# A change to a kernel

A Trainium2 kernel in raw Bass. Each change is traced through the code before it is run; then its result is given, and at the end why.

## The inputs

The reference program's inputs, by name, type and shape:

~~~text
x: float32 [100000, 128]
src: int32 [50000]
dst: int32 [50000]
edge_weight: float32 [50000]
L0_gnn_W: float32 [128, 128]
L0_gnn_b: float32 [128]
L1_gnn_W_self: float32 [128, 128]
L1_gnn_b_self: float32 [128]
L1_gnn_W_nei: float32 [128, 128]
L1_gnn_b_nei: float32 [128]
L2_gnn_W1: float32 [128, 128]
L2_gnn_W2: float32 [128, 128]
L3_gnn_Wg: float32 [256, 128]
L3_gnn_bg: float32 [128]
L3_gnn_Ws: float32 [128, 128]
L3_gnn_bs: float32 [128]
L3_gnn_Wr: float32 [128, 128]
L3_gnn_br: float32 [128]
~~~

## The kernel

This version passes the check below. Parts that the changes do not touch are left out, as marked.

~~~python
from contextlib import ExitStack
import numpy as np
import concourse.bass as bass
from concourse import mybir
F32 = mybir.dt.float32
BF16 = mybir.dt.bfloat16
F16 = mybir.dt.float16
I32 = mybir.dt.int32
ALU = mybir.AluOpType
ACT = mybir.ActivationFunctionType
AX = mybir.AxisListType
P = 128
NODES = 100000
EDGES = 50000
EPS = 1e-5
WIN = 160
NW = 4
BATCH = WIN * NW
NT = BATCH // P
BATCHES = -(-NODES // BATCH)
PADDED = BATCHES * BATCH
TAIL = NODES - (BATCHES - 1) * BATCH
CAP = 125
EROWS = EDGES // CAP
COLS = 400
HALO = CAP
SPAN = COLS + 2 * HALO
WINDOWS = 640
GROUPS = WINDOWS // P
HI = WINDOWS // 32
WUSED = BATCHES * NW
GROUP = 4
LAST_RANK = P
SLOTS = 4
ROW = P + 3
INV, NMEAN, NMI = P, P + 1, P + 2
PARAMS = 20
SRC, DST, LOC, DEG, EWT = 0, 4, 8, 12, 16
TILES = EDGES // CAP
TRASH = PADDED
SUM = P + 1
REC = 4
X_LATER = (2, 1, 1, 1)
STORE = (8, 7, 7, 5)
DVE_MSG = {1: 2, 2: 0}
NOWHERE = -4096.0
def settle(eng, moved):
    eng.sem_inc(moved, 1)
class Batch:
    def __init__(self, i, c):
        self.i, self.c = i, c
        self.n = SLOTS * i + c
        self.slot = c % SLOTS
        self.lap = i + c // SLOTS
    def back(self, k):
        return Batch(self.i, self.c - k)
    @property
    def before(self):
        return isinstance(self.n, int) and self.n < 0
    @property
    def real(self):
        return not isinstance(self.n, int) or 0 <= self.n < BATCHES
class Event:
    def __init__(self, sem, layers, moved):
        self.sem, self.layers, self.moved = sem, layers, moved
    def wait(self, eng, layer, b):
        if not b.before:
            base = BATCHES * sum(l < layer for l in self.layers)
            eng.wait_ge(self.sem, base + b.n + 1)
            if eng.engine == mybir.EngineType.SP and not isinstance(b.n, int):
                settle(eng, self.moved)
class Landed:
    def __init__(self, sems, per, moved):
        self.sems, self.per, self.moved = sems, per, moved
    def wait(self, eng, layer, b):
        if not b.before:
            laps = len(range(b.slot, BATCHES, SLOTS))
            base = sum(v for l, v in self.per.items() if l < layer) * laps
            eng.wait_ge(self.sems[b.slot], base + self.per[layer] * (b.lap + 1))
            if eng.engine == mybir.EngineType.SP and not isinstance(b.n, int):
                settle(eng, self.moved)
    def all(self, eng, layer):
        for s in range(SLOTS):
            last = Batch(0, range(s, BATCHES, SLOTS)[-1])
            last.slot, last.lap = s, last.n // SLOTS
            self.wait(eng, layer, last)
def steps(eng, depth, body):
    first = -(-depth // SLOTS) + 1
    last = (BATCHES - 1) // SLOTS
    for i in range(first):
        for u in range(SLOTS):
            body(Batch(i, u))
    with eng.Fori(first, last) as i:
        for u in range(SLOTS):
            body(Batch(i, u))
    for t in range(last * SLOTS, BATCHES + depth):
        body(Batch(t // SLOTS, t % SLOTS))
def build(nc, x, src, dst, edge_weight, W0, b0, W_self, b_self, W_nei, b_nei, W1, W2,
# ... lines 99 to 101 left out
    with ctx:
        def sem(name):
            return ctx.enter_context(nc.semaphore(name))
        def sb(name, shape, dt=F32, of=ctx):
            return of.enter_context(nc.sbuf_tensor(name, shape, dt))
        def dram(name, shape, dt=F32):
            return nc.dram_tensor(name, shape, dt, kind="Internal").ap()
# ... lines 109 to 113 left out
        ident = sb("ident", [P, P])
# ... lines 115 to 118 left out
        flag = sb("flag", [1, 1], I32)
# ... lines 120 to 139 left out
        def pre(name, shape, dt=F32):
            return sb(name, shape, dt, early)
        dst_halo = pre("dst_halo", [CAP, SPAN], I32)
# ... lines 143 to 160 left out
        ones_col = pre("ones_col", [P, 1])
# ... lines 162 to 187 left out
        r_later = pre("r_later", [CAP, CAP], F16)
        r_all = pre("r_all", [CAP, CAP], F16)
        swid = pre("swid", [CAP, COLS], I32)
        swid_i = pre("swid_i", [CAP, COLS], I32)
        swidf = pre("swidf", [CAP, COLS + 1])
        r_scrap = pre("r_scrap", [CAP, 2, WUSED], F16)
        rank = pre("rank", [CAP, GROUP])
        rank_max = pre("rank_max", [CAP, GROUP])
        rank_row = pre("rank_row", [CAP, GROUP])
        rank_win = pre("rank_win", [CAP, GROUP])
        aside = pre("aside", [CAP, GROUP])
        spare = pre("spare", [CAP, COLS])
        spill = pre("spill", [CAP, 1])
        place = pre("place", [CAP, 2, GROUP], I32)
        rec = pre("rec", [CAP, 2, GROUP, REC], I32)
        src_raw = pre("src_raw", [CAP, COLS], I32)
        ew_raw = pre("ew_raw", [CAP, COLS], I32)
# ... lines 205 to 208 left out
        records = pre("records", [CAP, COLS, REC], I32)
# ... lines 210 to 213 left out
        rows = sb("rows", [P, SLOTS, 2 * NW, ROW])
        xn = sb("xn", [P, SLOTS, NT, ROW])
        xo = sb("xo", [P, SLOTS, NT, ROW])
# ... lines 217 to 226 left out
        stat = sb("stat", [P, SLOTS, NT, 6])
# ... lines 228 to 246 left out
        ps_e = ctx.enter_context(nc.psum_tensor("ps_e", [P, 1024], F32))
        ps_t = ctx.enter_context(nc.psum_tensor("ps_t", [P, 1024], F32))
        ps_o = ctx.enter_context(nc.psum_tensor("ps_o", [P, 2, 1024], F32))
        joined = sem("joined")
        moved = sem("moved")
        ALL = (0, 1, 2, 3)
        def ev(name, layers=ALL):
            return Event(sem(name), [l for l in layers if l in ALL], moved)
        def landed(name, per):
            return Landed([sem(f"{name}{s}") for s in range(SLOTS)], {l: v for l, v in per.items() if l in ALL}, moved)
        ep_in = landed("ep_in", {l: 16 for l in ALL})
        gathered = landed("gathered", {0: 64, 1: 64, 2: 64, 3: 128})
        x_in = landed("x_in", {l: 16 for l in ALL})
        x_stored = landed("x_stored", {l: 16 for l in ALL})
        x_tail = sem("x_tail")
# ... lines 262 to 277 left out
        n_aggt = ev("n_aggt", (0, 1, 2))
# ... lines 279 to 282 left out
        n_mm = ev("n_mm")
        n_out = ev("n_out")
        n_stats = ev("n_stats", (0, 1, 2))
# ... lines 286 to 319 left out
        def join(eng, k):
            eng.drain().then_inc(joined, 1)
            eng.wait_ge(joined, 5 * k)
# ... lines 323 to 346 left out
        r_const = sem("r_const")
        r_empty = sem("r_empty")
        r_blank = sem("r_blank")
        r_records = sem("r_records")
        r_win = sem("r_win")
        r_mm = sem("r_mm")
        r_rank = sem("r_rank")
        r_step = sem("r_step")
        r_place = sem("r_place")
# ... lines 356 to 358 left out
        r_spill = sem("r_spill")
        r_spilled = sem("r_spilled")
        GROUPS_OF_TILES = TILES // GROUP
# ... lines 362 to 384 left out
            def body(i, u):
                pool.wait_ge(r_place, 2 * i + u + 1)
                pool.wait_ge(r_rec_in[u], 16 * i + 16)
                settle(pool, moved)
                for k in range(GROUP):
                    nc.gpsimd.indirect_dma_start(
                        by_src, bass.IndirectOffsetOnAxis(ap=place[:, u, k:k + 1], axis=0), rec[:, u, k, :], None
                    ).then_inc(r_out[u], 16)
# ... lines 393 to 396 left out
        def pe_rank(pe):
            def add(u, mat, q, start, stop):
                for a, b in ((0, 512), (512, WUSED)):
                    mm = pe.matmul(ps_o[0:CAP, u, a:b], mat[:], is_win[:, q, a:b], start=start, stop=stop,
                                   skip_group_check=True)
                return mm
            def body(t, c, first):
                pe.wait_ge(r_win, t + 1)
                if c > 1 or not first:
                    pe.wait_ge(r_rank, t - 1)
                    add(c % 2, r_later, (c - 2) % 4, False, False)
                if c > 0 or not first:
                    add(c % 2, r_all, (c - 1) % 4, first and c == 1, False)
                add(c % 2, r_earlier, c % 4, first and c == 0, True).then_inc(r_mm, 1)
            pe.wait_ge(r_const, 7)
            for c in range(4):
                body(c, c, True)
            with pe.Fori(1, TILES // 4) as i:
                for c in range(4):
                    body(4 * i + c, c, False)
        def dve_rank(dve):
            v = nc.vector
            def windows_of(t, c, first):
                if not first:
                    dve.wait_ge(r_mm, t - 1)
                v.tensor_scalar(is_win[:, c % 4, :], iota_w[:, 0:WUSED],
                                swidf[:, t:t + 1] if isinstance(t, int) else swidf[:, bass.ds(t, 1)], None,
                                ALU.is_equal).then_inc(r_win, 1)
            def take_rank(t, c):
                if not isinstance(t, int) or t > 1:
                    dve.wait_ge(r_rank, t - 1)
                dve.wait_ge(r_mm, t + 1)
                v.tensor_tensor_reduce(out=r_scrap[:, c % 2, :], in0=ps_o[0:CAP, c % 2, 0:WUSED], in1=is_win[:, c % 4, :],
                                       scale=1.0, scalar=0.0, op0=ALU.mult, op1=ALU.add,
                                       accum_out=rank[:, c % 4:c % 4 + 1]).then_inc(r_rank, 1)
            def place_a(g):
                dve.wait_ge(r_rank, GROUP * g + GROUP)
                v.tensor_tensor(rank_max[:], rank_max[:], rank[:], ALU.max).then_inc(r_step, 1)
                v.tensor_scalar(rank_row[:], rank[:], float(LAST_RANK), float(WINDOWS), ALU.min, ALU.mult
                                ).then_inc(r_step, 1)
                v.scalar_tensor_tensor(out=aside[:], in0=rank[:], scalar=float(LAST_RANK), in1=spare[:, own(g)],
                                       op0=ALU.is_ge, op1=ALU.mult).then_inc(r_step, 1)
            def place_b(g):
                dve.wait_ge(r_step, 4 * g + 3)
                v.tensor_tensor(rank_win[:], rank_row[:], swidf[:, own(g)], ALU.add).then_inc(r_step, 1)
            def place_c(g, u, i):
                if not isinstance(i, int) or i > 0:
                    dve.wait_ge(r_out[u], 16 * GROUP * i)
                dve.wait_ge(r_step, 4 * g + 4)
                v.tensor_tensor(place[:, u, :], rank_win[:], aside[:], ALU.add).then_inc(r_place, 1)
            def own(g):
                return slice(GROUP * g, GROUP * (g + 1)) if isinstance(g, int) else bass.ds(GROUP * g, GROUP)
            windows_of(0, 0, True)
            windows_of(1, 1, True)
            for t in range(1, 8):
                if t == 5:
                    place_b(0)
                take_rank(t - 1, t - 1)
                if t == 5:
                    place_c(0, 0, 0)
                windows_of(t + 1, t + 1, t < 3)
                if t == 4:
                    place_a(0)
            with dve.Fori(1, TILES // 8) as i:
                for c in range(8):
                    if c == 1:
                        place_b(2 * i - 1)
                    if c == 5:
                        place_b(2 * i)
                    if c == 0:
                        dve.wait_ge(r_place, 2 * i - 1)
                    if c == 4:
                        dve.wait_ge(r_place, 2 * i)
                    take_rank(8 * i + c - 1, (c - 1) % 8)
                    if c == 1:
                        place_c(2 * i - 1, 1, i - 1)
                    if c == 5:
                        place_c(2 * i, 0, i)
                    windows_of(8 * i + c + 1, c + 1, False)
                    if c == 0:
                        place_a(2 * i - 1)
                    if c == 4:
                        place_a(2 * i)
            take_rank(TILES - 1, TILES - 1)
            dve.wait_ge(r_place, GROUPS_OF_TILES - 1)
            place_a(GROUPS_OF_TILES - 1)
            place_b(GROUPS_OF_TILES - 1)
            place_c(GROUPS_OF_TILES - 1, 1, GROUPS_OF_TILES // 2 - 1)
        dst_rows = dst.rearrange("(p c) -> p c", c=COLS)
        edge_rows = [src.rearrange("(r c) -> r c", c=CAP), dst.rearrange("(r c) -> r c", c=CAP),
                     edge_weight.rearrange("(r c) -> r c", c=CAP), inv_dram.rearrange("(r c) -> r c", c=CAP)]
        def sp_prepare(sp):
            sp.dma_start(dst_halo[:, HALO:HALO + COLS], dst_rows).then_inc(p_dst[0], 16)
            sp.wait_ge(p_halo, 1)
            sp.dma_start(dst_halo[1:CAP, 0:HALO], dst_rows[0:CAP - 1, COLS - HALO:COLS]).then_inc(p_dst[1], 16)
            sp.dma_start(dst_halo[0:CAP - 1, HALO + COLS:SPAN], dst_rows[1:CAP, 0:HALO]).then_inc(p_dst[2], 16)
            sp.dma_start(src_raw[:], src.rearrange("(p c) -> p c", c=COLS)).then_inc(p_raw, 16)
            sp.dma_start(ew_raw[:], edge_weight.bitcast(I32).rearrange("(p c) -> p c", c=COLS)).then_inc(p_raw, 16)
            for k, w in enumerate((W0, W_self, W_nei)):
                sp.dma_start(w_raw[:, k, :], w).then_inc(p_w, 16)
# ... lines 497 to 567 left out
        def act_prepare(act):
            pass
        def pe_prepare(pe):
# ... lines 571 to 578 left out
            mm.then_inc(p_count, 1)
            pe.wait_ge(p_upto, 1)
            pe.matmul(ps_o[0:HI, 1, 0:1], rows_up[:], upto[:, 31:32], start=True, stop=True).then_inc(p_rank, 1)
            pe.wait_ge(p_upto, 2)
            pe.matmul(ps_e[0:1, 0:1], bad[:], ones_col[0:CAP, :], start=True, stop=False)
            pe.matmul(ps_e[0:1, 0:1], bad_hi[:], ones_col[0:HI, :], start=False, stop=False)
            for f in range(4):
                pe.wait_ge(p_tab, f + 1)
                if f:
                    pe.wait_ge(p_tabc, f)
                for q in range(GROUPS):
                    mm = pe.transpose(ps_t[0:CAP, q * P:(q + 1) * P], table[:, f, q, :], ident[:])
                mm.then_inc(p_tabt, 1)
            pe_rank(pe)
            pe.wait_ge(r_spill, 1)
            pe.matmul(ps_e[0:1, 0:1], spill[:], ones_col[0:CAP, :], start=False, stop=True).then_inc(r_spilled, 1)
        def dve_prepare(dve):
            v = nc.vector
            n = [0]
            def done(ins):
                n[0] += 1
                ins.then_inc(p_step, 1)
                dve.wait_ge(p_step, n[0])
            v.memset(dst_halo[:, 0:HALO], -1)
            v.memset(dst_halo[:, HALO + COLS:SPAN], 1 << 20).then_inc(p_halo, 1)
            v.memset(params_src[:], 0)
            v.memset(eps_col[:], EPS)
# ... lines 606 to 670 left out
            dve.wait_ge(p_rank, 1)
            v.tensor_copy(over[:, 0:1], ps_o[0:HI, 1, 0:1]).then_inc(p_upto, 1)
            dve.wait_ge(p_upto, 2)
            v.tensor_scalar(low[:], low[:], over[:, 0:1], None, ALU.add).then_inc(p_low, 1)
            dve.wait_ge(p_lowin, 16)
            done(v.tensor_scalar(row0[:], low_w[:], 1.0 / CAP, -(CAP // 2) / CAP, ALU.mult, ALU.add))
            done(v.tensor_scalar(row0f[:], row0[:], float(EROWS - 1), None, ALU.min))
            v.tensor_copy(row0[:], row0f[:])
            v.tensor_scalar(row1[:], row0f[:], 1.0, float(EROWS - 1), ALU.add, ALU.min).then_inc(p_rows, 1)
            done(v.scalar_tensor_tensor(out=start[:], in0=row0f[:], scalar=-float(CAP), in1=low_w[:],
                                        op0=ALU.mult, op1=ALU.add))
            for q in range(GROUPS):
                v.tensor_scalar(in0[:, q, :], iota_slot[:], start[:, q:q + 1], None, ALU.is_ge)
                v.tensor_scalar(in1[:, q, :], iota_slot[:], start[:, q:q + 1], None, ALU.is_lt)
            done(v.memset(dtab[:], 0.0))
            dve.wait_ge(p_fetch, 16 * 8 * GROUPS)
            for f in range(4):
                a = fetched_i[:, f] if f < 2 else fetched_f[:, f - 2]
                v.tensor_tensor(part[:, 0], a[:, 0], in0[:], ALU.mult)
                done(v.tensor_tensor(part[:, 1], a[:, 1], in1[:], ALU.mult))
                done(v.tensor_tensor(table[:, f], part[:, 0], part[:, 1], ALU.add))
                dve.sem_inc(p_tab, 1)
            to = params[:].bitcast(F32)
            wins = BATCHES * NW
            def column(tab, at):
                return tab[0:CAP, 0:BATCHES, at:at + NW]
            def windows(ap):
                return ap[0:CAP, 0:wins].rearrange("p (n k) -> p n k", k=NW)
# ... lines 699 to 709 left out
            done(v.memset(to[:, :, LOC:LOC + NW], NOWHERE))
            v.tensor_scalar(column(to, LOC), windows(dtab), NOWHERE, None, ALU.add)
            dve.wait_ge(p_tabt, 3)
            v.tensor_copy(column(to, EWT), windows(ps_t)).then_inc(p_tabc, 1)
            dve.wait_ge(p_tabt, 4)
            done(v.tensor_copy(column(to, DEG), windows(ps_t)))
            v.memset(rank_max[:], 0.0)
            v.memset(records[:], 0)
            done(v.tensor_scalar(swid[:], src_raw[:], 5, None, ALU.arith_shift_right))
            done(v.tensor_scalar(swid_i[:], swid[:], 0.2, -0.4, ALU.mult, ALU.add))
            v.memset(swidf[:, COLS:COLS + 1], -1.0)
            done(v.tensor_copy(swidf[:, 0:COLS], swid_i[:]))
            v.scalar_tensor_tensor(out=records[:].bitcast(F32)[:, :, 1], in0=swidf[:, 0:COLS], scalar=-float(WIN),
                                   in1=src_raw[:], op0=ALU.mult, op1=ALU.add)
            dve.wait_ge(r_const, 7)
            v.tensor_tensor(spare[:], spare[:], swidf[:, 0:COLS], ALU.subtract)
            v.tensor_copy(records[:, :, 0], dst_halo[:, HALO:HALO + COLS])
            done(v.tensor_copy(records[:, :, 2], ew_raw[:]))
            dve.sem_inc(r_records, 1)
            dve_rank(dve)
            done(v.tensor_reduce(spill[:], rank_max[:], AX.X, ALU.max))
            v.tensor_scalar(spill[:], spill[:], float(LAST_RANK), None, ALU.is_ge).then_inc(r_spill, 1)
            dve.wait_ge(r_spilled, 1)
            done(v.tensor_scalar(flag[:], ps_e[0:1, 0:1], 1.0, None, ALU.min))
            dve.wait_ge(r_table_in, 16)
            zeroed_rows = v.memset(rows[96:P], 0.0)
            done(zeroed_rows)
            by_window = src_table[:, 0:WUSED, :].rearrange("p (n k) d -> p n k d", k=NW)
            for f, at in enumerate((SRC, LOC, EWT)):
                last = v.tensor_copy(params_src[:, 0:BATCHES, at:at + NW], by_window[:, :, :, f])
            done(last)
        def node_rows(l, b, r=NT):
            return nodes[l][bass.ds(BATCH * b.n, r * P), :].rearrange("(r p) c -> p r c", p=P)
        def edge_params(b, at, n=NW):
            return ep[:, b.slot, at:at + n].bitcast(F32)
        def sp_layer(sp, l):
            store = STORE[l]
            width = P if l == 0 else ROW
            def body(t):
# ... lines 749 to 758 left out
                if b.real:
                    n_out.wait(sp, l, b.back(SLOTS))
                    if l:
                        n_norm.wait(sp, l, b.back(SLOTS))
                    if l == 0 and isinstance(b.n, int) and b.n == BATCHES - 1:
                        sp.dma_start(xn[:, b.slot, 0, 0:P], x[NODES - TAIL:NODES - TAIL + P, :]
                                     ).then_inc(x_in.sems[b.slot], 16)
                        sp.dma_start(xn[0:TAIL - P, b.slot, 1, 0:P], x[NODES - TAIL + P:NODES, :]
                                     ).then_inc(x_tail, 16)
                    else:
                        sp.dma_start(xn[:, b.slot, :, 0:width], node_rows(l, b)).then_inc(x_in.sems[b.slot], 16)
                b = t.back(store)
                if not b.real:
                    return
                if l < 3:
                    n_fin.wait(sp, l, b)
                    sp.dma_start(node_rows(l + 1, b), xo[:, b.slot]).then_inc(x_stored.sems[b.slot], 16)
                else:
                    n_out.wait(sp, l, b)
                    if isinstance(b.n, int) and b.n == BATCHES - 1:
                        sp.dma_start(out[NODES - TAIL:NODES - TAIL + P, :], xo[:, b.slot, 0, 0:P]
                                     ).then_inc(x_stored.sems[b.slot], 16)
                        sp.dma_start(out[NODES - TAIL + P:NODES, :], xo[0:TAIL - P, b.slot, 1, 0:P]
                                     ).then_inc(out_tail, 16)
                        sp.wait_ge(out_tail, 16)
                    else:
                        sp.dma_start(out[bass.ds(BATCH * b.n, BATCH), :].rearrange("(r p) c -> p r c", p=P),
                                     xo[:, b.slot, :, 0:P]).then_inc(x_stored.sems[b.slot], 16)
            steps(sp, store, body)
            x_stored.all(sp, l)
# ... lines 789 to 804 left out
                    ).then_inc(gathered.sems[b.slot], 16)
            steps(pool, 0, body)
        def add_update(dve, l, b):
            s = b.slot
            n_mm.wait(dve, l, b)
            x_in.wait(dve, l, b)
            if l == 0 and isinstance(b.n, int) and b.n == BATCHES - 1:
                dve.wait_ge(x_tail, 16)
            x_stored.wait(dve, l, b.back(SLOTS))
            if l == 1:
                nc.vector.scalar_tensor_tensor(out=xo[:, s, :, 0:P], in0=update(l, b), scalar=0.0,
                                               in1=xn[:, s, :, 0:P], op0=ALU.max, op1=ALU.add
                                               ).then_inc(n_out.sem, 1)
            else:
                nc.vector.tensor_tensor(xo[:, s, :, 0:P], update(l, b), xn[:, s, :, 0:P], ALU.add
                                        ).then_inc(n_out.sem, 1)
        def row_stats(dve, l, b):
            s = b.slot
            n_out.wait(dve, l, b)
            for r in range(NT):
                last = nc.vector.bn_stats(stat[:, s, r, :], xo[:, s, r, 0:P])
            last.then_inc(n_stats.sem, 1)
        def row_means(dve, l, b):
            s = b.slot
            n_stats.wait(dve, l, b)
            n_std.wait(dve, l, b.back(SLOTS))
            settle(dve, moved)
            for r in range(NT):
                last = nc.vector.bn_aggr(var[:, s, r, :], stat[:, s, r, :])
            last.then_inc(n_var.sem, 1)
        def update(l, b):
            return ps_o[:, 0 if l == 3 else b.c % 2, 0:BATCH].rearrange("p (r f) -> p r f", f=P)
        def row_inverses(dve, l, b):
            s = b.slot
            n_std.wait(dve, l, b)
            nc.vector.reciprocal(xo[:, s, :, INV], std[:, s, :]).then_inc(n_inv.sem, 1)
            nc.vector.tensor_scalar(xo[:, s, :, NMEAN], var[:, s, :, 0], -1.0, None, ALU.mult).then_inc(n_mean.sem, 1)
        def row_last(dve, l, b):
            s = b.slot
            n_inv.wait(dve, l, b)
            n_mean.wait(dve, l, b)
            nc.vector.tensor_tensor(xo[:, s, :, NMI], xo[:, s, :, NMEAN], xo[:, s, :, INV], ALU.mult
                                    ).then_inc(n_fin.sem, 1)
        def dve_layer(dve, l):
            v = nc.vector
            def body0(t):
# ... lines 851 to 863 left out
                if e.real:
# ... lines 865 to 871 left out
                    v.tensor_tensor(sel[:, s, 0:BATCH].rearrange("p (w j) -> p w j", w=NW), iota_win[:],
                                    edge_params(e, LOC).rearrange("p (w a) -> p w a", a=1)
                                    .to_broadcast([P, NW, WIN]), ALU.is_equal).then_inc(e_sel.sem, 1)
                    e_stats.wait(dve, l, e)
                    e_nmi.wait(dve, l, e.back(SLOTS))
                    e_std.wait(dve, l, e.back(SLOTS))
                    settle(dve, moved)
                    for w in range(NW):
                        last = v.bn_aggr(evar[:, s, w, :], estat[:, s, w, :])
                    last.then_inc(e_var.sem, 1)
                if old.real:
                    row_inverses(dve, l, old)
                if new.real:
                    add_update(dve, l, new)
                if old.real:
                    row_last(dve, l, old)
                if new.real:
                    row_stats(dve, l, new)
            def body12(t):
                new, summed, old, e, turned = t.back(4), t.back(5), t.back(6), t.back(2), t.back(3)
                if e.real:
                    s = e.slot
                    gathered.wait(dve, l, e)
                    ep_in.wait(dve, l, e)
                    v.tensor_tensor(scale[:, s, :], rows[:, s, 0:NW, INV], edge_params(e, DEG if l == 1 else EWT),
                                    ALU.mult).then_inc(e_scale.sem, 1)
                if summed.real:
                    row_means(dve, l, summed)
                if e.real:
                    e_agg.wait(dve, l, e.back(SLOTS))
                    for w in range(DVE_MSG[l]):
                        last = v.tensor_scalar(msg[:, s, w, :], rows[:, s, w, 0:P], rows[:, s, w, NMEAN:NMEAN + 1],
                                               0.0, ALU.add, ALU.max)
                    if l == 1:
                        last.then_inc(e_norm.sem, 1)
                    e_scale.wait(dve, l, e)
                    for w in range(NW):
                        last = v.tensor_scalar(sel[:, s, WIN * w:WIN * (w + 1)], iota_win[:, 0, :],
                                               edge_params(e, LOC + w, 1), scale[:, s, w:w + 1],
                                               ALU.is_equal, ALU.mult)
                    last.then_inc(e_sel.sem, 1)
                if new.real:
                    add_update(dve, l, new)
                if l == 2 and turned.real:
                    s = turned.slot
                    n_tr.wait(dve, l, turned)
                    n_aggt.wait(dve, l, turned)
                    n_mm.wait(dve, l, turned.back(SLOTS))
                    v.scalar_tensor_tensor(out=prod_t[:, s, :], in0=ps_t[:, 0:BATCH], scalar=0.0,
                                           in1=agg_t[:, s, :], op0=ALU.max, op1=ALU.mult).then_inc(n_prod.sem, 1)
                if old.real:
                    row_inverses(dve, l, old)
                if new.real:
                    row_stats(dve, l, new)
                if old.real:
                    row_last(dve, l, old)
# ... lines 928 to 953 left out
        def sums_psum(l, b):
            return ps_t if l == 0 and b.c % 2 else ps_e
        def act_layer(act, l):
            a = nc.scalar
            def new_std(b):
                n_var.wait(act, l, b)
                n_inv.wait(act, l, b.back(SLOTS))
                a.activation(std[:, b.slot, :], var[:, b.slot, :, 1], ACT.Sqrt, bias=eps_col[:]
                             ).then_inc(n_std.sem, 1)
            def normalise_nodes(b):
                s = b.slot
                x_in.wait(act, l, b)
                n_tr.wait(act, l, b.back(SLOTS))
                for r in range(NT):
                    last = a.activation(xh[:, s, r, :], xn[:, s, r, 0:P], ACT.Identity,
                                        bias=xn[:, s, r, NMI:NMI + 1], scale=xn[:, s, r, INV:INV + 1])
                last.then_inc(n_norm.sem, 1)
            def take_aggregate(b):
                s = b.slot
                e_agg.wait(act, l, b)
                n_mm.wait(act, l, b.back(SLOTS))
                a.copy(agg_t[:, s, :].rearrange("p (w j) -> p w j", w=NW),
                       sums_psum(l, b)[:].rearrange("p (w j) -> p w j", w=NW)[:, :, 0:WIN]).then_inc(n_aggt.sem, 1)
            def take_nodes(b):
                s = b.slot
                n_tr.wait(act, l, b)
                n_mm.wait(act, l, b.back(SLOTS))
                a.activation(h_t[:, s, :], ps_t[:, 0:BATCH], ACT.Relu).then_inc(n_ht.sem, 1)
            def body0(t):
# ... lines 983 to 986 left out
                    gathered.wait(act, l, b)
                    e_agg.wait(act, l, b.back(SLOTS))
                    for w in range(NW):
                        last = a.activation(msg[:, s, w, :], rows[:, s, w, 0:P], ACT.Relu,
                                            bias=enmi[:, s, w:w + 1], scale=einv[:, s, w:w + 1])
                    last.then_inc(e_norm.sem, 1)
                b = t.back(4)
                if b.real:
                    take_aggregate(b)
                b = t.back(6)
                if b.real:
                    new_std(b)
                b = t.back(2)
                if b.real:
                    e_var.wait(act, l, b)
                    e_inv.wait(act, l, b.back(SLOTS))
                    a.activation(estd[:, b.slot, :], evar[:, b.slot, :, 1], ACT.Sqrt, bias=eps_col[:]
                                 ).then_inc(e_std.sem, 1)
            def body12(t):
                b = t.back(4)
                if l == 1 and b.real:
                    take_nodes(b)
                b = t.back(2)
                if b.real:
                    s = b.slot
                    gathered.wait(act, l, b)
                    e_agg.wait(act, l, b.back(SLOTS))
                    for w in range(DVE_MSG[l], NW):
                        last = a.activation(msg[:, s, w, :], rows[:, s, w, 0:P], ACT.Relu,
                                            bias=rows[:, s, w, NMEAN:NMEAN + 1])
                    last.then_inc(e_normd.sem, 1)
                b = t.back(3)
                if b.real:
                    take_aggregate(b)
                b = t.back(5)
                if b.real:
                    new_std(b)
                b = t.back(2)
                if b.real:
                    normalise_nodes(b)
# ... lines 1027 to 1053 left out
        def pe_layer(pe, l):
            def aggregate(b):
                s = b.slot
                if l < 2:
                    e_norm.wait(pe, l, b)
                if l:
                    e_normd.wait(pe, l, b)
                e_sel.wait(pe, l, b)
                n_aggt.wait(pe, l, b.back(1 if l else 2))
                for w in range(NW):
                    mm = pe.matmul(sums_psum(l, b)[:, 2 * P * w:2 * P * w + WIN], msg[:, s, w, :],
                                   sel[:, s, WIN * w:WIN * (w + 1)], start=True, stop=True)
                mm.then_inc(e_agg.sem, 1)
            def turn_nodes(b):
                n_norm.wait(pe, l, b)
                (n_prod if l == 2 else n_ht).wait(pe, l, b.back(1))
                for r in range(NT):
                    mm = pe.transpose(ps_t[:, P * r:P * (r + 1)], xh[:, b.slot, r, :], ident[:])
                mm.then_inc(n_tr.sem, 1)
            def start_with(b, bias):
                o = 0 if l == 3 else b.c % 2
                pe.matmul(ps_o[:, o, 0:4 * P], ones3[:], bias[:].rearrange("p q f -> p (q f)"),
                          start=True, stop=False, skip_group_check=True)
                pe.matmul(ps_o[:, o, 4 * P:BATCH], ones3[:], bias[:, 0, :],
                          start=True, stop=False, skip_group_check=True)
            def body012(t):
                first = t.back(4 if l == 0 else 3)
                if first.real:
                    aggregate(first)
                b = t.back(5 if l == 0 else 4)
                if b.real:
                    products(b)
                if l and first.real:
                    turn_nodes(first)
            def products(b):
                s = b.slot
                n_aggt.wait(pe, l, b)
                if l == 1:
                    n_ht.wait(pe, l, b)
                if l == 2:
                    n_prod.wait(pe, l, b)
                n_out.wait(pe, l, b.back(2))
                if l < 2:
                    start_with(b, (bias0, bias1)[l])
                terms = {0: [(agg_t, w0t)], 1: [(h_t, wselft), (agg_t, wneit)], 2: [(agg_t, w1), (prod_t, w2)]}[l]
                for r in range(NT):
                    for k, (left, w) in enumerate(terms):
                        mm = pe.matmul(ps_o[:, b.c % 2, P * r:P * (r + 1)], left[:, s, P * r:P * (r + 1)], w[:],
                                       start=(l == 2 and k == 0), stop=(k == len(terms) - 1),
                                       skip_group_check=True)
                mm.then_inc(n_mm.sem, 1)
            def body3(t):
                e = t.back(3)
# ... lines 1107 to 1116 left out
                if b.real:
                    s = b.slot
                    n_out.wait(pe, l, b.back(1))
                    n_ht.wait(pe, l, b)
                    start_with(b, bias3)
# ... lines 1122 to 1148 left out
        def fetches(l, k):
            return 16 * TILES * sum(len(fetch[m]) for m in range(l - k, l)), 16 * len(fetch[l])
        class Steps:
            def __init__(self, eng, sem, base, per):
                self.eng, self.sem, self.base, self.per = eng, sem, base, per
            def turn(self, t):
                self.at, self.n = self.base + self.per * t, 0
            def __call__(self, ins):
                self.n += 1
                assert self.n <= self.per
                ins.then_inc(self.sem, 1)
                self.eng.wait_ge(self.sem, self.at + self.n)
        EDGE_STEPS = 13
        NODE_STEPS = 11
        def general_zero(eng, k):
            with eng.Fori(0, BATCHES) as t:
                eng.dma_start(sums[bass.ds(BATCH * t, BATCH), :].rearrange("(r p) c -> p r c", p=P),
                              g_zero[:].rearrange("p (r c) -> p r c", c=SUM)).then_inc(g_zeroed, 16)
            eng.dma_start(sums[TRASH:TRASH + P, :], g_zero[:, 0:SUM]).then_inc(g_zeroed, 16)
            eng.wait_ge(g_zeroed, 16 * (BATCHES + 1) * (k + 1))
        def sp_edges(sp, l, k):
            general_zero(sp, k)
            with sp.Fori(0, TILES) as t:
                sp.dma_start(g_edge[:], edges[:, bass.ds(t, 1), :].rearrange("p a c -> p (a c)")
                             ).then_inc(g_edge_in, 16)
                sp.wait_ge(g_added, 16 * TILES * k + 16 * t + 16)
                settle(sp, moved)
# ... lines 1176 to 1272 left out
        def per_batch(eng, body):
            with eng.Fori(0, BATCHES - 1) as t:
                body(t)
            body(BATCHES - 1)
# ... lines 1277 to 1359 left out
        def act_nodes(act, l, k):
            a = nc.scalar
            def body(t):
                n = BATCHES * k + t + 1
                act.wait_ge(gn_var, 2 * n - 1)
                a.activation(std[:, 0, :], var[:, 0, :, 1], ACT.Sqrt, bias=eps_col[:]).then_inc(gn_std, 1)
                act.wait_ge(gn_tr, n)
                a.copy(agg_t[:, 0, :], ps_e[:, 0:BATCH])
                a.activation(h_t[:, 0, :], ps_t[:, 0:BATCH], ACT.Relu).then_inc(gn_take, 1)
                act.wait_ge(gn_var, 2 * n)
                a.activation(std[:, 0, :], var[:, 0, :, 1], ACT.Sqrt, bias=eps_col[:]).then_inc(gn_std, 1)
            per_batch(act, body)
# ... lines 1372 to 1412 left out
        def nothing(eng, l, k):
            pass
        @block.sync
        def _(sp):
            program(sp, sp_prepare, sp_layer, sp_edges, sp_nodes)
        @block.gpsimd
        def _(pool):
            program(pool, pool_prepare, pool_layer, pool_edges, nothing)
        @block.scalar
        def _(act):
            program(act, act_prepare, act_layer, act_edges, act_nodes)
        @block.tensor
        def _(pe):
            program(pe, pe_prepare, pe_layer, pe_edges, pe_nodes)
        @block.vector
        def _(dve):
            program(dve, dve_prepare, dve_layer, dve_edges, dve_nodes)
_INS = ["x", "src", "dst", "edge_weight", "L0_gnn_W", "L0_gnn_b", "L1_gnn_W_self", "L1_gnn_b_self",
        "L1_gnn_W_nei", "L1_gnn_b_nei", "L2_gnn_W1", "L2_gnn_W2", "L3_gnn_Wg", "L3_gnn_bg", "L3_gnn_Ws",
        "L3_gnn_bs", "L3_gnn_Wr", "L3_gnn_br"]
def kernel(**inputs):
# ... lines 1434 to 1437 left out
    for name in _INS:
        a = np.ascontiguousarray(inputs[name])
        arrays[f"in_{name}"] = a
        args.append(nc.dram_tensor(f"in_{name}", a.shape, mybir.dt.from_np(a.dtype), kind="ExternalInput").ap())
    args.append(nc.dram_tensor("out_x", (NODES, P), F32, kind="ExternalOutput").ap())
# ... lines 1443 to 1446 left out
~~~

## The check

Each version is built for the chip and then run in the instruction-level simulator with its race detector on. The run must end, and the outputs must be finite and agree with the reference within bounds. A version can fail by a data race, a semaphore race, a deadlock, NaN or inf, wrong values, a read of memory that it has not written, or a refusal by the build. The simulator fills memory that was never written with NaN and refuses most reads of bytes that still belong to an earlier tile. The race detector takes semaphore waits and drains, with what follows from them, as order. Queue order serves between TensorE's matmuls and transposes, except in the row-tile case below; on another engine it does not order a compute instruction's write after an earlier compute instruction's read, whatever the distance. It also counts as data races, when nothing orders them, two engines on one PSUM bank and 32-partition quadrant, reads included; two matmuls from different row tiles of one tiling mode into one bank and quadrant; and two Pool instructions in which different Q7 cores both read or both write the same 16 partitions, the cores being counted from each operand's start partition. A wait on an engine's compute instruction covers its earlier compute instructions. Most reads of SBUF or PSUM bytes last written under another tensor's name are refused, padding included.

## Change 1, to the kernel above

~~~diff
--- before.py
+++ after.py
@@ -191,7 +191,7 @@
         swid_i = pre("swid_i", [CAP, COLS], I32)
         swidf = pre("swidf", [CAP, COLS + 1])
         r_scrap = pre("r_scrap", [CAP, 2, WUSED], F16)
-        rank = pre("rank", [CAP, GROUP])
+        rank = pre("rank", [CAP, 2, GROUP])
         rank_max = pre("rank_max", [CAP, GROUP])
         rank_row = pre("rank_row", [CAP, GROUP])
         rank_win = pre("rank_win", [CAP, GROUP])
@@ -428,13 +428,15 @@
                 dve.wait_ge(r_mm, t + 1)
                 v.tensor_tensor_reduce(out=r_scrap[:, c % 2, :], in0=ps_o[0:CAP, c % 2, 0:WUSED], in1=is_win[:, c % 4, :],
                                        scale=1.0, scalar=0.0, op0=ALU.mult, op1=ALU.add,
-                                       accum_out=rank[:, c % 4:c % 4 + 1]).then_inc(r_rank, 1)
-            def place_a(g):
+                                       accum_out=rank[:, c // 4 % 2, c % 4:c % 4 + 1]).then_inc(r_rank, 1)
+            def place_a(g, u):
+                if not isinstance(g, int) or g > 0:
+                    dve.wait_ge(r_place, g)
                 dve.wait_ge(r_rank, GROUP * g + GROUP)
-                v.tensor_tensor(rank_max[:], rank_max[:], rank[:], ALU.max).then_inc(r_step, 1)
-                v.tensor_scalar(rank_row[:], rank[:], float(LAST_RANK), float(WINDOWS), ALU.min, ALU.mult
+                v.tensor_tensor(rank_max[:], rank_max[:], rank[:, u], ALU.max).then_inc(r_step, 1)
+                v.tensor_scalar(rank_row[:], rank[:, u], float(LAST_RANK), float(WINDOWS), ALU.min, ALU.mult
                                 ).then_inc(r_step, 1)
-                v.scalar_tensor_tensor(out=aside[:], in0=rank[:], scalar=float(LAST_RANK), in1=spare[:, own(g)],
+                v.scalar_tensor_tensor(out=aside[:], in0=rank[:, u], scalar=float(LAST_RANK), in1=spare[:, own(g)],
                                        op0=ALU.is_ge, op1=ALU.mult).then_inc(r_step, 1)
             def place_b(g):
                 dve.wait_ge(r_step, 4 * g + 3)
@@ -449,39 +451,35 @@
             windows_of(0, 0, True)
             windows_of(1, 1, True)
             for t in range(1, 8):
+                take_rank(t - 1, t - 1)
                 if t == 5:
                     place_b(0)
-                take_rank(t - 1, t - 1)
+                windows_of(t + 1, t + 1, t < 3)
+                if t == 4:
+                    place_a(0, 0)
                 if t == 5:
                     place_c(0, 0, 0)
-                windows_of(t + 1, t + 1, t < 3)
-                if t == 4:
-                    place_a(0)
             with dve.Fori(1, TILES // 8) as i:
                 for c in range(8):
+                    take_rank(8 * i + c - 1, (c - 1) % 8)
                     if c == 1:
                         place_b(2 * i - 1)
                     if c == 5:
                         place_b(2 * i)
+                    windows_of(8 * i + c + 1, c + 1, False)
                     if c == 0:
-                        dve.wait_ge(r_place, 2 * i - 1)
+                        place_a(2 * i - 1, 1)
                     if c == 4:
-                        dve.wait_ge(r_place, 2 * i)
-                    take_rank(8 * i + c - 1, (c - 1) % 8)
+                        place_a(2 * i, 0)
                     if c == 1:
                         place_c(2 * i - 1, 1, i - 1)
                     if c == 5:
                         place_c(2 * i, 0, i)
-                    windows_of(8 * i + c + 1, c + 1, False)
-                    if c == 0:
-                        place_a(2 * i - 1)
-                    if c == 4:
-                        place_a(2 * i)
             take_rank(TILES - 1, TILES - 1)
-            dve.wait_ge(r_place, GROUPS_OF_TILES - 1)
-            place_a(GROUPS_OF_TILES - 1)
+            place_a(GROUPS_OF_TILES - 1, 1)
             place_b(GROUPS_OF_TILES - 1)
             place_c(GROUPS_OF_TILES - 1, 1, GROUPS_OF_TILES // 2 - 1)
+            dve.wait_ge(r_step, 4 * GROUPS_OF_TILES)
         dst_rows = dst.rearrange("(p c) -> p c", c=COLS)
         edge_rows = [src.rearrange("(r c) -> r c", c=CAP), dst.rearrange("(r c) -> r c", c=CAP),
                      edge_weight.rearrange("(r c) -> r c", c=CAP), inv_dram.rearrange("(r c) -> r c", c=CAP)]
@@ -582,6 +580,9 @@
             pe.wait_ge(p_upto, 2)
             pe.matmul(ps_e[0:1, 0:1], bad[:], ones_col[0:CAP, :], start=True, stop=False)
             pe.matmul(ps_e[0:1, 0:1], bad_hi[:], ones_col[0:HI, :], start=False, stop=False)
+            pe_rank(pe)
+            pe.wait_ge(r_spill, 1)
+            pe.matmul(ps_e[0:1, 0:1], spill[:], ones_col[0:CAP, :], start=False, stop=True).then_inc(r_spilled, 1)
             for f in range(4):
                 pe.wait_ge(p_tab, f + 1)
                 if f:
@@ -589,9 +590,6 @@
                 for q in range(GROUPS):
                     mm = pe.transpose(ps_t[0:CAP, q * P:(q + 1) * P], table[:, f, q, :], ident[:])
                 mm.then_inc(p_tabt, 1)
-            pe_rank(pe)
-            pe.wait_ge(r_spill, 1)
-            pe.matmul(ps_e[0:1, 0:1], spill[:], ones_col[0:CAP, :], start=False, stop=True).then_inc(r_spilled, 1)
         def dve_prepare(dve):
             v = nc.vector
             n = [0]
@@ -683,6 +681,24 @@
                 v.tensor_scalar(in0[:, q, :], iota_slot[:], start[:, q:q + 1], None, ALU.is_ge)
                 v.tensor_scalar(in1[:, q, :], iota_slot[:], start[:, q:q + 1], None, ALU.is_lt)
             done(v.memset(dtab[:], 0.0))
+            v.memset(rank_max[:], 0.0)
+            v.memset(records[:], 0)
+            done(v.tensor_scalar(swid[:], src_raw[:], 5, None, ALU.arith_shift_right))
+            done(v.tensor_scalar(swid_i[:], swid[:], 0.2, -0.4, ALU.mult, ALU.add))
+            v.memset(swidf[:, COLS:COLS + 1], -1.0)
+            done(v.tensor_copy(swidf[:, 0:COLS], swid_i[:]))
+            v.scalar_tensor_tensor(out=records[:].bitcast(F32)[:, :, 1], in0=swidf[:, 0:COLS], scalar=-float(WIN),
+                                   in1=src_raw[:], op0=ALU.mult, op1=ALU.add)
+            dve.wait_ge(r_const, 7)
+            v.tensor_tensor(spare[:], spare[:], swidf[:, 0:COLS], ALU.subtract)
+            v.tensor_copy(records[:, :, 0], dst_halo[:, HALO:HALO + COLS])
+            done(v.tensor_copy(records[:, :, 2], ew_raw[:]))
+            dve.sem_inc(r_records, 1)
+            dve_rank(dve)
+            done(v.tensor_reduce(spill[:], rank_max[:], AX.X, ALU.max))
+            v.tensor_scalar(spill[:], spill[:], float(LAST_RANK), None, ALU.is_ge).then_inc(r_spill, 1)
+            dve.wait_ge(r_spilled, 1)
+            done(v.tensor_scalar(flag[:], ps_e[0:1, 0:1], 1.0, None, ALU.min))
             dve.wait_ge(p_fetch, 16 * 8 * GROUPS)
             for f in range(4):
                 a = fetched_i[:, f] if f < 2 else fetched_f[:, f - 2]
@@ -713,31 +729,12 @@
             v.tensor_copy(column(to, EWT), windows(ps_t)).then_inc(p_tabc, 1)
             dve.wait_ge(p_tabt, 4)
             done(v.tensor_copy(column(to, DEG), windows(ps_t)))
-            v.memset(rank_max[:], 0.0)
-            v.memset(records[:], 0)
-            done(v.tensor_scalar(swid[:], src_raw[:], 5, None, ALU.arith_shift_right))
-            done(v.tensor_scalar(swid_i[:], swid[:], 0.2, -0.4, ALU.mult, ALU.add))
-            v.memset(swidf[:, COLS:COLS + 1], -1.0)
-            done(v.tensor_copy(swidf[:, 0:COLS], swid_i[:]))
-            v.scalar_tensor_tensor(out=records[:].bitcast(F32)[:, :, 1], in0=swidf[:, 0:COLS], scalar=-float(WIN),
-                                   in1=src_raw[:], op0=ALU.mult, op1=ALU.add)
-            dve.wait_ge(r_const, 7)
-            v.tensor_tensor(spare[:], spare[:], swidf[:, 0:COLS], ALU.subtract)
-            v.tensor_copy(records[:, :, 0], dst_halo[:, HALO:HALO + COLS])
-            done(v.tensor_copy(records[:, :, 2], ew_raw[:]))
-            dve.sem_inc(r_records, 1)
-            dve_rank(dve)
-            done(v.tensor_reduce(spill[:], rank_max[:], AX.X, ALU.max))
-            v.tensor_scalar(spill[:], spill[:], float(LAST_RANK), None, ALU.is_ge).then_inc(r_spill, 1)
-            dve.wait_ge(r_spilled, 1)
-            done(v.tensor_scalar(flag[:], ps_e[0:1, 0:1], 1.0, None, ALU.min))
             dve.wait_ge(r_table_in, 16)
-            zeroed_rows = v.memset(rows[96:P], 0.0)
-            done(zeroed_rows)
             by_window = src_table[:, 0:WUSED, :].rearrange("p (n k) d -> p n k d", k=NW)
             for f, at in enumerate((SRC, LOC, EWT)):
                 last = v.tensor_copy(params_src[:, 0:BATCHES, at:at + NW], by_window[:, :, :, f])
             done(last)
+            done(v.memset(rows[96:P], 0.0))
         def node_rows(l, b, r=NT):
             return nodes[l][bass.ds(BATCH * b.n, r * P), :].rearrange("(r p) c -> p r c", p=P)
         def edge_params(b, at, n=NW):
@@ -772,6 +769,8 @@
                     return
                 if l < 3:
                     n_fin.wait(sp, l, b)
+                    if l == 0:
+                        n_out.wait(sp, l, b)
                     sp.dma_start(node_rows(l + 1, b), xo[:, b.slot]).then_inc(x_stored.sems[b.slot], 16)
                 else:
                     n_out.wait(sp, l, b)
@@ -808,8 +807,6 @@
             s = b.slot
             n_mm.wait(dve, l, b)
             x_in.wait(dve, l, b)
-            if l == 0 and isinstance(b.n, int) and b.n == BATCHES - 1:
-                dve.wait_ge(x_tail, 16)
             x_stored.wait(dve, l, b.back(SLOTS))
             if l == 1:
                 nc.vector.scalar_tensor_tensor(out=xo[:, s, :, 0:P], in0=update(l, b), scalar=0.0,
@@ -837,6 +834,8 @@
         def row_inverses(dve, l, b):
             s = b.slot
             n_std.wait(dve, l, b)
+            if l == 0:
+                x_stored.wait(dve, l, b.back(SLOTS))
             nc.vector.reciprocal(xo[:, s, :, INV], std[:, s, :]).then_inc(n_inv.sem, 1)
             nc.vector.tensor_scalar(xo[:, s, :, NMEAN], var[:, s, :, 0], -1.0, None, ALU.mult).then_inc(n_mean.sem, 1)
         def row_last(dve, l, b):
@@ -881,9 +880,6 @@
                     last.then_inc(e_var.sem, 1)
                 if old.real:
                     row_inverses(dve, l, old)
-                if new.real:
-                    add_update(dve, l, new)
-                if old.real:
                     row_last(dve, l, old)
                 if new.real:
                     row_stats(dve, l, new)
@@ -990,6 +986,11 @@
                         last = a.activation(msg[:, s, w, :], rows[:, s, w, 0:P], ACT.Relu,
                                             bias=enmi[:, s, w:w + 1], scale=einv[:, s, w:w + 1])
                     last.then_inc(e_norm.sem, 1)
+                b = t.back(5)
+                if b.real:
+                    n_mm.wait(act, l, b)
+                    x_stored.wait(act, l, b.back(SLOTS))
+                    a.copy(xo[:, b.slot, :, 0:P], update(l, b)).then_inc(n_out.sem, 1)
                 b = t.back(4)
                 if b.real:
                     take_aggregate(b)
@@ -1078,23 +1079,36 @@
                           start=True, stop=False, skip_group_check=True)
             def body012(t):
                 first = t.back(4 if l == 0 else 3)
-                if first.real:
+                if l and first.real:
                     aggregate(first)
                 b = t.back(5 if l == 0 else 4)
                 if b.real:
                     products(b)
+                if l == 0 and first.real:
+                    aggregate(first)
                 if l and first.real:
                     turn_nodes(first)
             def products(b):
                 s = b.slot
-                n_aggt.wait(pe, l, b)
+                if l:
+                    n_aggt.wait(pe, l, b)
                 if l == 1:
                     n_ht.wait(pe, l, b)
                 if l == 2:
                     n_prod.wait(pe, l, b)
                 n_out.wait(pe, l, b.back(2))
+                if l == 0:
+                    x_in.wait(pe, l, b)
+                    if isinstance(b.n, int) and b.n == BATCHES - 1:
+                        pe.wait_ge(x_tail, 16)
                 if l < 2:
                     start_with(b, (bias0, bias1)[l])
+                if l == 0:
+                    for r in range(NT):
+                        pe.matmul(ps_o[:, b.c % 2, P * r:P * (r + 1)], ident[:], xn[:, s, r, 0:P],
+                                  start=False, stop=False, skip_group_check=True)
+                if l == 0:
+                    n_aggt.wait(pe, l, b)
                 terms = {0: [(agg_t, w0t)], 1: [(h_t, wselft), (agg_t, wneit)], 2: [(agg_t, w1), (prod_t, w2)]}[l]
                 for r in range(NT):
                     for k, (left, w) in enumerate(terms):
~~~

### Trace

1. The hunks in order.
 - `rank` becomes `[CAP, 2, GROUP]`, 16 bytes more per partition.
 - `take_rank` accumulates into half `c // 4 % 2`. `place_a(g, u)` reads `rank[:, u]` and waits `r_place >= g`.
 - `dve_rank` puts `take_rank` first in each trip, drops its separate `r_place` waits, and ends with a wait on `r_step` 400.
 - `pe_prepare` runs `pe_rank` and the spill matmul (ps_o, ps_e) before the `p_tab` transposes (ps_t).
 - `dve_prepare` moves the record and rank block ahead of the `p_fetch` wait, and `rows[96:P]` is zeroed last.
 - The SP store in layer 0 also waits `n_out`.
 - `add_update` loses the `x_tail` wait. `row_inverses` gains an `x_stored` wait. `body0` on VectorE loses `add_update`.
 - ScalarE `body0` copies ps_o to `xo` and increments `n_out`.
 - PE layer 0 runs products before aggregate, and adds `xn` through `ident` matmuls.

2. Rank indices. In the prologue, `take_rank(0..3)` fills half 0 and `place_a(0, 0)` at t=4 reads it. t=5 and t=6 write half 1, columns 0 and 1, with t=7 writing column 2. In the loop with i=1, c=0, `take_rank(7, 7)` writes half 1, column 3, and `place_a(1, 1)` waits r_rank 8, which that instruction supplies. At c=4, `take_rank(11, 3)` closes half 0 and `place_a(2, 0)` waits 12. The tail is `take_rank(399, 399)`: 399//4=99, half 1, column 3, and `place_a(99, 1)` waits 400. Halves and counts agree.

3. Can a new rank overwrite a half that is still being read? VectorE queue order does not settle a write after a read. Half 1 is read by `place_a(2i-1, 1)` at c=0; `place_b` at c=1 waits `r_step, 4 * g + 3`, which covers all three reads; half 1 is next written at c=5. Half 0 is read at c=4, `place_b` waits at c=5, and the next write is at c=1 of the following trip. Ordered.

4. The scratch tensors of the placing.
 - `place_a(g)` rewrites `aside`, which `place_c(g-1)` read. The wait `r_place >= g` means that g placements, 0 to g-1, are complete.
 - `rank_row` was read by `place_b(g-1)`, complete through `4 * g + 4` in `place_c(g-1)`.
 - `rank_win` is rewritten by `place_b(g)`, after the same `r_place` wait.
 - `rank_max` is read back one group later, after the step waits.
 These waits name VectorE increments issued earlier, so none waits on itself. For i=49 the `place_a` groups are 97 and 98; group 99 is in the tail. 100 groups of 4 give r_step 400, equal to the last wait.

5. `is_win` and ps_o in the ranking. `windows_of(t)` waits r_mm t-1, so matmuls through t-2 have ended, including the `r_later` read of tile t-4. The VectorE read of tile t-4 is closed by `take_rank(t-2)` waiting r_rank t-3. PE step t waits r_rank t-1 before writing half t%2. The largest window column is 8*49+7+1=400, the extra `swidf` column set to -1. The moves inside the trip do not alter these pairs.

6. Does moving `pe_rank` upset PSUM? The earlier use of `ps_o[0:HI, 1, 0:1]` is read by the copy to `over`, whose completion makes `p_upto` 2, and PE waits that before `pe_rank`. The open sum in ps_e is in another tensor from ps_o and ps_t, so no `start` clears its bits. The `flag` read follows `r_spilled`. The transposes still wait p_tab and p_tabc.

7. Does the new order make a cycle? VectorE ranks, then fills tables; PE ranks, then transposes. Both moved together. `r_out` comes from Pool and the record loads need `r_records`, which VectorE now gives earlier. No printed line makes records or ranks depend on `p_tab` or on the copied parameter columns. Parts of `sp_prepare`, `pool_prepare`, `sp_rank` and `pool_rank` are left out, so their queue order cannot be confirmed.

8. The moved block reads `src_raw`, `ew_raw` and `dst_halo`. It carries no `p_raw` wait in either position; VectorE lines 606 to 670 precede the new position and 699 to 709 follow it, both unseen. No printed line places that wait in the later gap, so no fault follows. `r_const` is still waited before `spare` and the ranking, and inside the block each dependent read ahead of the ranking follows a `done`. `rows[96:P]` starts at partition 96 and is followed by `done`, before the layers.

9. Layer 0 sums. `start_with` writes columns 0:512 and 512:640 with `start=True`, one matmul per bank. The five new matmuls use `start=False` at P*r: r=0..3 in the first bank, r=4 at 512:640 in the second. The Trainium skill's PSUM page says that a matmul without `first_mm` adds where the bits are set, and `start_with` set those columns. `ident` is fp32 [128,128] and `xn[:, s, r, 0:P]` is fp32 SBUF [128,128], so the product is `xn` itself. The products then add to it. The residual is present once, since the VectorE `add_update` is gone from `body0`.

10. Who orders `xn`? PE waits `x_in`, and for batch 156 `x_tail`. That batch (slot 0) loads 160 rows; the other rows keep finite data from batch 152, so unrelated partitions multiply by zero without NaN. SP reloads a slot after `n_out(b-4)`: the ScalarE copy waited `n_mm`, attached to the last product. The skill's TensorE page has matmuls complete in program order, so the earlier `xn` reads are complete.

11. Who orders ps_o and `xo`? `products(b)` waits `n_out(b-2)`, now the ScalarE copy that read the same pair of banks; b+1 uses the other pair. ScalarE may read fp32 PSUM and write SBUF, and both patterns are [128, 5, 128]. Before writing, it waits `x_stored(b-4)`. That DMA waited `n_fin(b-4)`, which VectorE issues after `row_stats(b-4)`, so the `bn_stats` read is closed too. `row_inverses` has its own `x_stored` wait before INV and NMEAN. SP waits both writers.

12. Removed VectorE waits: n_mm, x_in, x_tail and x_stored from `add_update`. `row_stats` waits `n_out`. Reuse of `stat` is still closed: `row_inverses` waits n_std of a recent batch, which ScalarE gives after n_var, after the older `bn_aggr`. `row_last` directly after `row_inverses` waits both n_inv and n_mean.

13. Does the layer 0 pipeline hang? At t, PE `products(t-5)` needs n_aggt(t-5), ScalarE trip t-1, which needs e_agg(t-5), PE trip t-1. It needs n_out(t-7), ScalarE trip t-2. ScalarE trip t then copies t-5 and takes aggregate t-4, which PE issues after its products without needing that copy. First trip: aggregate(0) at t=4, products(0) at t=5, copy(0) at t=5. Batch 156 is at the unrolled t=161, where `b.n` is an int. The copy's x_stored(t-9) belongs to SP trip t-1, since the store is 8 back. That trip's load is in part unseen; if `X_LATER` sets it 2 back, it needs n_out(t-7), already given.

14. `n_out.sem` is raised by ScalarE in layer 0 and VectorE later. `x_stored.all` plus `join` would separate the layers; `program` is left out, so the placing is unseen, yet no printed line lets the layers overlap.

15. Weighing: no printed line yields a fault. The riskiest access is the ScalarE write of `xo`, closed by `x_stored.wait(act, l, b.back(SLOTS))`; next is the PE read of `xn`, closed by `x_in.wait` and `x_tail`. What remains is the unseen `p_raw` wait and the unseen queue order in preparation. The forecast is a pass.

Verdict before the run: it passes the check (chance of passing: 80 in 100).

### Result

The version passed the check.

## Why change 1 passed

A near version failed with a data race:

~~~text
PsumBankConflict: PSUM bank conflict (core 0): Activation READ(ps_o) and the earlier DVE READ(ps_o) both use PSUM bank 4, partitions 0-31, and nothing orders them: the earlier instruction is DVE instruction #1869 and engine Activation is only synchronized with DVE instructions through #1856.
Prior Instruction I-8438 : DVE BNStats out=[dt.float32@stat_set+18:[[120, 128], [1, 6]]] in=[dt.float32@ps_o_set+384:[[2048, 128], [1, 128]]] 
Current Instruction I-2883 : ACT TensorCopy wait:S[n_mm]>=1 out=[dt.float32@xo_set:[[2620, 128], [131, 5], [1, 128]]] in=[dt.float32@ps_o_set:[[2048, 128], [1, 640]]]  update:S[n_out]++1
~~~

From that version to this one (the hunks that bear on the fault; 10 others are left out):

~~~diff
--- before.py
+++ after.py
@@ -884,12 +881,7 @@
                 if old.real:
                     row_inverses(dve, l, old)
+                    row_last(dve, l, old)
                 if new.real:
-                    s = new.slot
-                    n_mm.wait(dve, l, new)
-                    for r in range(NT):
-                        last = v.bn_stats(stat[:, s, r, :], ps_o[:, new.c % 2, P * r:P * (r + 1)])
-                    last.then_inc(n_stats.sem, 1)
-                if old.real:
-                    row_last(dve, l, old)
+                    row_stats(dve, l, new)
             def body12(t):
                 new, summed, old, e, turned = t.back(4), t.back(5), t.back(6), t.back(2), t.back(3)
@@ -1105,5 +1099,4 @@
                 n_out.wait(pe, l, b.back(2))
                 if l == 0:
-                    n_stats.wait(pe, l, b.back(2))
                     x_in.wait(pe, l, b)
                     if isinstance(b.n, int) and b.n == BATCHES - 1:
~~~

The easiest place to break is the result in `ps_o` of layer 0, which moved from VectorE to ScalarE. Now `a.copy(xo[:, b.slot, :, 0:P], update(l, b))` is its only reader. The statistics come from `xo`: `row_stats` runs `n_out.wait(dve, l, b)`, then `bn_stats(stat[:, s, r, :], xo[:, s, r, 0:P])`. PE reuses the pair of banks after `n_out.wait(pe, l, b.back(2))`, which the copy raises.

The near version ran `v.bn_stats(stat[:, s, r, :], ps_o[:, new.c % 2, P * r:P * (r + 1)])` after only `n_mm.wait(dve, l, new)`. The ScalarE copy waited `n_mm` as well, so the two were siblings of one event with nothing between them. The message names that pair: I-8438 reads from offset 384, the r=3 block, and I-2883 reads 640 columns from offset 0, which run past bank 4's 512; the two meet in bank 4. Its `n_stats.wait(pe, l, b.back(2))` held PE back, not ScalarE.

The rule that two engines' reads of one bank and quadrant conflict comes from the check and the message. The Trainium skill's PSUM page agrees: it measured ScalarE and VectorE reads together raising `PSUM_COLLISION`, with mostly wrong data. The near version on a chip is not run; its two reads could overlap there.

The trace in hindsight. Step 11 with step 12 decided it: `products(b)` waits on the ScalarE copy, and `row_stats` waits `n_out`. Neither states the rule the near version broke, that two reading engines on one bank conflict too.

The recounts hold: r_step 400, last window column 400, batch 156 in slot 0 with 160 rows, its copy at t=161.

Steps 7 and 8 rested on left-out preparation lines, step 13 on an assumed `X_LATER` use, and step 14 on the unseen `program`. The pass settles that, in the simulator, these gave no fault; it settles nothing about the chip.

To carry over. When the evacuation of a PSUM result moves to another engine, list every other reader of that bank and check that each is ordered against the new one, or reads the SBUF copy after its event; waiting on the same matmul event does not order two readers.
